# Two transformer layers: cross-attention, then top-two routed experts, over 64 sequences

A Trainium2 kernel in Tile, and a series of changes to it. Each change is traced through the code, then its result is given.

The residual of 64 sequences stays on chip in 16 tiles of four sequences each, and each attention layer runs as one software pipeline of `B + 5` iterations. In iteration `it`, the rounds (four in the first layer, two in the second) compute the row maxima of batch `it` and the exponentials of batch `it - 2`, `shift` serves batch `it - 1`, `values` serves batch `it - 3`, and the output projection finishes batch `it - 5`. Keys and values alternate between two buffers by group parity, and all PSUM work rotates through eight `bank` tiles. The `aside` objects interleave the router and the experts: the first layer scatters rows to DRAM and processes them in tiles of 256 rows, while the second layer applies gate shares to `hT` directly. Order comes from tracked tile dependencies, and in the first layer's loop PE, ScalarE, VectorE and GpSimd issue in the written order.

## The inputs

The reference program's inputs, by name, type and shape:

~~~text
x: float32 [64, 128, 128]
fside_BxSxS_0: float32 [64, 128, 128]
ctx_1024: float32 [64, 120, 128]
L0_xattn_Wq: float32 [128, 128]
L0_xattn_bq: float32 [128]
L0_xattn_Wk: float32 [128, 128]
L0_xattn_bk: float32 [128]
L0_xattn_Wv: float32 [128, 128]
L0_xattn_bv: float32 [128]
L0_xattn_Wp: float32 [128, 128]
L0_xattn_bp: float32 [128]
L0_ffn_wqkv: float32 [24, 128]
L0_ffn_w1: float32 [8, 704, 128]
L0_ffn_w2: float32 [8, 128, 352]
L1_xattn_W_q: float32 [128, 128]
L1_xattn_b_q: float32 [128]
L1_xattn_W_k: float32 [128, 128]
L1_xattn_b_k: float32 [128]
L1_xattn_W_v: float32 [128, 128]
L1_xattn_b_v: float32 [128]
L1_xattn_W_o: float32 [128, 128]
L1_xattn_b_o: float32 [128]
L1_ffn_Wg: float32 [8, 128]
L1_ffn_bg: float32 [8]
L1_ffn_W1: float32 [8, 64, 128]
L1_ffn_W2: float32 [8, 128, 64]
~~~

## The kernel

This version passes the check below. Parts that the changes do not touch are left out, as marked.

~~~python
from contextlib import ExitStack
import concourse.bass as bass
import concourse.tile as tile
from concourse import mybir
from concourse.masks import make_identity
from concourse._compat import with_exitstack
F32 = mybir.dt.float32
I32 = mybir.dt.int32
AF = mybir.ActivationFunctionType
ALU = mybir.AluOpType
AX = mybir.AxisListType
PSUM = bass.MemoryType.PSUM
ET = mybir.EngineType
ORDERED = {ET.PE, ET.Activation, ET.DVE, ET.Pool}
B = 64
GB = 4
NG = B // GB
S = 128
D = 128
H = 16
HD = 8
NV = 2
NS = 4
KF = 128
KC = 120
E = 8
ROW = D + E
F = 352
NF = 3
TT = 256
CAP = B * S + TT
NTL = (2 * B * S + E * (TT - 1)) // TT
GA = 10
NA = (2 * GA * GB * S - E * (TT - 1)) // TT
R = 64
EPS = 1e-5
SCALE = HD ** -0.5
BIG = 3.0e38
@with_exitstack
def transformer_kernel(ctx, tc, a, out):
    nc = tc.nc
    const = ctx.enter_context(tc.tile_pool(name="const", bufs=1))
    resid = ctx.enter_context(tc.tile_pool(name="resid", bufs=1))
    xg = []
    for g in range(NG):
        t = resid.tile([S, GB, D], F32, name=f"x_{g}", tag=f"x_{g}")
        xg.append(t)
    def load_x(g):
        nc.sync.dma_start(
            xg[g], a["x"][g * GB : (g + 1) * GB].rearrange("b p d -> p b d")
        )
# ... lines 52 to 54 left out
    ident = const.tile([128, 128], F32, name="ident")
    make_identity(nc, ident)
    power = const.tile([128, 1], F32, name="power")
    nc.vector.memset(power, -0.5)
    def load_const(name, shape, src):
        t = const.tile(shape, F32, name=f"c_{name}", tag=f"c_{name}")
        nc.sync.dma_start(t, src)
        return t
    def load_row(name, n):
        return load_const(name, [128, n], a[name].partition_broadcast(128))
    def attention_weights(p, names=("wq", "wk", "wv", "wo", "bq", "bk", "bv", "bo")):
        columns = {"bq": NS, "bk": NV, "bqf": 1}
        return {
            n: load_row(p + n, D) if n in ("bv", "bo")
            else load_const(p + n, [D, columns.get(n, D)], a[p + n])
            for n in names
        }
    l0 = attention_weights("a0_", ("wk", "bk"))
    kmask = load_const("kmask", [128, NV], a["kmask"])
    stat = ctx.enter_context(tc.tile_pool(name="stat", bufs=4))
    rows = ctx.enter_context(tc.tile_pool(name="rows", bufs=2))
    class Norm:
        def __init__(self, n):
            self.mv = const.tile([S, B, 2], F32, name=f"mv_{n}", tag=f"mv_{n}")
            self.rstd = const.tile([S, B], F32, name=f"rstd_{n}", tag=f"rstd_{n}")
            self.n = n
            self.halves = {}
        def stats(self, b):
            if self.n < 2:
                if b % GB == 0:
                    self.halves[b // GB] = stat.tile(
# ... lines 86 to 89 left out
            st = stat.tile([S, 6], F32, name="st", tag="st")
            nc.vector.bn_stats(st, xg[b // GB][:, b % GB, :])
            nc.vector.bn_aggr(self.mv[:, b, :], st)
        def alone(self, b0, b1, xn):
            for b in range(b0, b1):
                st = stat.tile([S, 6], F32, name="st", tag="st")
# ... lines 96 to 105 left out
        def put_together(self, g):
# ... lines 107 to 109 left out
            d = stat.tile([S, 2, GB], F32, name="d", tag="d")
# ... lines 111 to 131 left out
        def normed(self, g, pool=rows, bufs=2, width=D, xn=None, js=range(GB)):
            if xn is None:
                xn = pool.tile([S, GB, width], F32, name="xn", tag="xn", bufs=bufs)
            for j in js:
                b = g * GB + j
                nc.gpsimd.tensor_scalar(
                    xn[:, j, :D], xg[g][:, j, :], self.mv[:, b, 0:1], self.rstd[:, b : b + 1],
                    ALU.add, ALU.mult,
                )
            return xn
        def turned(self, made, pt, dst):
            for j in range(GB):
                nc.tensor.transpose(pt[:, j * S : (j + 1) * S], made[:, j, :D], ident)
            nc.scalar.copy(dst, pt)
    norms = [Norm(n) for n in range(4)]
    keep = ctx.enter_context(tc.tile_pool(name="keep", bufs=1))
    K2, VS, NM = [], [], []
    for s in range(2):
        k = keep.tile([128, NV, GB, KF + KC], F32, name=f"k2_{s}", tag=f"k2_{s}")
        K2.append(k)
        v = keep.tile([KF, GB, H // 2, 2, 32], F32, name=f"v_{s}", tag=f"v_{s}")
        VS.append([v])
        m = keep.tile([S, 2, 128], F32, name=f"nm_{s}", tag=f"nm_{s}")
        nc.vector.memset(m, 0.0)
        NM.append(m)
    def zeros_and_ones(v):
        nc.gpsimd.memset(v, 0.0)
        for i in range(2):
            nc.gpsimd.memset(v[:, :, :, i, 16 * i + HD : 16 * i + HD + 1], 1.0)
# ... lines 161 to 185 left out
    def attention(layer, w, norm, first, aside):
# ... lines 187 to 190 left out
        with ExitStack() as es:
            work = es.enter_context(tc.tile_pool(name=f"work{layer}", bufs=2))
            banks = es.enter_context(tc.tile_pool(name=f"banks{layer}", bufs=8, space=PSUM))
            k2 = [t[:, :, :, :nk] for t in K2]
            vs = [[cv[0][:n0]] for cv in VS]
            if first:
                for s in range(2):
                    v = work.tile([128, GB, H // 2, 2, 32], F32, name="vc", tag="vc")
# ... lines 199 to 202 left out
            def loads(g):
                n = KF if first else KC
                t = work.tile([D, GB, n], F32, name="kvT", tag="kvT")
                nc.sync.dma_start(t, a["fsideT" if first else "ctxT"][:, g * GB : (g + 1) * GB, :])
                src[g] = t
            def context_k(g):
                for v in range(NV):
                    nc.sync.dma_start(
                        k2[g % 2][:, v, :, KF:], a["ctx_k"][:, v, g * GB : (g + 1) * GB, :]
                    )
            def context_v(g):
                nc.sync.dma_start(
                    vs[g % 2][1].rearrange("k b h i w -> k b (h i w)"),
                    a["ctx_v"][:, g * GB : (g + 1) * GB, :],
                )
            def context(g):
                if first:
                    context_k(g)
                    context_v(g)
            def mtile():
                return banks.tile([128, 512], F32, name="bank", tag="bank")
            def prep_x(g):
                xnT = work.tile([D, GB * S], F32, name="xnT", tag="xnT", bufs=1)
                norm.turned(normed.pop(g), mtile(), xnT)
                xnTs[g] = xnT
                q4s[g] = work.tile([128, GB, NS, S], F32, name="q4", tag="q4", bufs=3 if first else 2)
                if not first:
                    qfs[g] = work.tile([128, GB, S], F32, name="qf", tag="qf")
# ... lines 231 to 247 left out
            def prep_k(g):
                keys_of(w, src[g], g, n0, mtile())
            def prep_heads(g):
                k4s[g] = work.tile([128, NS, GB, KC], F32, name="k4", tag="k4")
                for s in range(NS):
                    nc.vector.tensor_scalar(
                        k4s[g][:, s], k2[g % 2][:, s // 2], hmask[:, s : s + 1], None, ALU.mult
                    )
            def prep_v(g):
                values_of(w, src[g], g, n0, mtile())
            def prep_batch(j):
                if j == 0:
                    xnT = work.tile([D, GB * S], F32, name="xnT", tag="xnT", bufs=1)
                    xnTs[0] = xnT
                    q4s[0] = work.tile([128, GB, NS, S], F32, name="q4", tag="q4", bufs=3)
# ... lines 263 to 274 left out
            def prep(it, half):
                g, j = it // GB + 1, it % GB
                if not first:
                    if g == 1:
                        if (j, half) == (0, 0):
                            prep_k(1)
                            prep_v(1)
                        elif (j, half) == (0, 1):
                            prep_x(1)
                        elif j == 1:
                            prep_q(1, half)
                            if half:
                                prep_heads(1)
                    elif g < NG:
                        pieces = (
                            (), (lambda: prep_k(g), lambda: prep_heads(g)),
                            (lambda: prep_v(g), lambda: prep_x(g)),
                            (lambda: prep_q(g, 0), lambda: prep_q(g, 1)),
                        )[j]
                        if half < len(pieces):
                            pieces[half]()
                    return
                if half == 0 and it < GB - 1:
                    prep_batch(it + 1)
                if (it, half) == (0, 1):
                    prep_v(0)
                    norm_of(1)
                if (it, half) == (1, 1):
                    biased(0)
                if (it, half) == (2, 1):
                    prep_x(1)
                if (it, half) == (3, 0):
                    prep_q(1, 0)
                    prep_q(1, 1)
                if (j, half) == (3, 1):
                    if g + 1 < NG:
                        prep_x(g + 1)
                elif g >= NG:
                    return
                elif j == 0 and it:
                    prep_q(g, half)
                elif (j, half) == (2, 0):
                    prep_v(g)
                elif (j, half) == (2, 1):
                    prep_k(g)
# ... lines 320 to 324 left out
                def mm(u, s):
                    nc.tensor.matmul(
                        pa[:, u, :], lhsT=q4s[g][r, j, s, :], rhs=k2[g % 2][r, s // 2, j, :],
                        start=True, stop=True,
                    )
# ... lines 330 to 341 left out
                def reduce():
                    nc.vector.tensor_reduce(
                        nm[b % 2].rearrange("q i (a s) -> q a i s", s=16)[
                            :, 2 * ra + v : 2 * ra + v + len(slots) // 2, :, 0
                        ],
                        pa.rearrange("q (v i) k -> q v i k", i=2), AX.X, ALU.max, negate=True,
                    )
# ... lines 349 to 354 left out
                def mm(v):
                    nc.tensor.matmul(
                        pb[:n, v * 256 : (v + 1) * 256],
                        lhsT=k2[g % 2][r, v, j, k0 : k0 + n],
                        rhs=q4s[g][r, j, 2 * v : 2 * v + 2, :].rearrange("p s q -> p (s q)"),
                        start=True, stop=True,
                    )
                def exp():
                    nc.scalar.activation(ps_[b][:n, c, ra, :], pb[:n], AF.Exp, scale=SCALE)
# ... lines 364 to 374 left out
            def shift(b):
                g, j = divmod(b, GB)
                pm = mtile()[:, : 2 * S]
                for i in range(2):
                    nc.tensor.transpose(pm[:, i * S : (i + 1) * S], nm[b % 2][:, i, :], ident)
                for v in range(NV):
                    q = q4s[g][:, j, 2 * v : 2 * v + 2, :].rearrange("p i q -> p (i q)")
# ... lines 382 to 384 left out
            def values(b, v):
                g, j = divmod(b, GB)
                if v == 0:
                    pavs[b] = mtile()
                pav = pavs[b]
                p = ps_[b]
                for i in range(2):
                    for c, (_, n) in enumerate(chunks):
                        for ra in range(4):
                            nc.tensor.matmul(
                                pav[32 * ra : 32 * ra + 32, v * S : (v + 1) * S],
                                lhsT=vs[g % 2][c][:, j, 4 * v + ra, i, :],
                                rhs=p[:n, c, ra, (2 * v + i) * S : (2 * v + i + 1) * S],
                                start=(i == 0 and c == 0), stop=(i == 1 and c == nc_ - 1),
                            )
            def out1(b):
                ov = rows.tile([128, NV * S], F32, name="ov", tag="ov")
                nc.scalar.copy(ov, pavs.pop(b)[:, : NV * S])
                ots[b] = ov
            def out2(b):
                ov = ots.pop(b)
                pt = mtile()
                for v in range(NV):
                    nc.tensor.transpose(pt[:, v * 128 : (v + 1) * 128], ov[:, v * S : (v + 1) * S], ident)
                pt = pt[:, : NV * 128].rearrange("q (h w) -> q h w", w=16)
                rs = stat.tile([S, H], F32, name="rs", tag="rs")
                aside.probe = rs[0:1, 0:1]
                nc.vector.reciprocal(rs, pt[:, :, HD])
                o = rows.tile([S, H, HD], F32, name="o", tag="o")
                nc.vector.tensor_tensor(
                    o, pt[:, :, 0:HD], rs.unsqueeze(2).to_broadcast([S, H, HD]), ALU.mult
                )
                pts[b] = o
            def out3(b):
                pt = mtile()
                nc.tensor.transpose(pt[:, :S], pts.pop(b).rearrange("q h d -> q (h d)"), ident)
                oT = rows.tile([D, S], F32, name="oT", tag="oT")
                nc.scalar.copy(oT, pt[:, :S])
                oTs[b] = oT
            def out4(b):
                po = mtile()
                nc.tensor.matmul(po[:, :D], lhsT=oTs.pop(b), rhs=w["wo"], start=True, stop=True)
                pos_[b] = po
            def out5(b):
                xr = xg[b // GB][:, b % GB, :]
                nc.vector.tensor_tensor(xr, xr, pos_.pop(b)[:, :D], ALU.add)
                aside.made(b)
            def norm_of(g):
                if g < NG:
                    normed[g] = norm.normed(g)
                    biased(g)
            def biased(g):
                nc.gpsimd.tensor_tensor(
                    xg[g], xg[g], w["bo"].unsqueeze(1).to_broadcast([S, GB, D]), ALU.add
                )
            if first:
# ... lines 441 to 450 left out
            else:
                ps_[0] = work.tile([128, nc_, 4, 512], F32, name="p", tag="p")
# ... lines 453 to 460 left out
            for it in range(B + 5):
                def on(back, *steps):
                    b = it - back
                    if 0 <= b < B:
                        for f in steps:
                            f(b)
                def rounds(*which):
                    ba = it if it < B else None
                    bc = it - 2 if 0 <= it - 2 < B else None
                    for r in which:
                        if ba is not None or bc is not None:
                            round_(ba, bc, r)
                if first and it % GB == 2:
                    norm_of(it // GB + 2)
                if 2 <= it <= B + 1 and it - 2 not in ps_:
                    ps_[it - 2] = work.tile([128, nc_, 4, 512], F32, name="p", tag="p")
                if it % GB == 0 and 0 < it // GB + 1 < NG:
                    if it:
                        loads(it // GB + 1)
                vals = (lambda b: values(b, 0), lambda b: values(b, 1), out1)
                if first:
                    rounds(0)
                    on(5, out4)
                    on(1, shift)
                    on(5, out5)
                    aside.ahead(it)
                    aside.call(it, mtile)
                    rounds(1)
                    on(3, vals[0])
                    aside.call(it, mtile)
                    rounds(2)
                    on(3, *vals[1:])
                    if it % GB == 2 and it // GB + 1 < NG:
                        context(it // GB + 1)
                    prep(it, 0)
                    rounds(3)
                    on(4, out3)
                    on(3, out2)
                    prep(it, 1)
                    aside.end(it, work, mtile)
                else:
                    on(3, *vals)
                    rounds(0, 1)
                    aside.piece(mtile)
                    prep(it, 0)
                    on(4, out3)
                    on(3, out2)
                    on(5, out4)
                    aside.call(it, mtile)
                    prep(it, 1)
                    on(1, shift)
                    on(5, out5)
                    aside.ahead(it)
                    if it > GB and it % GB == 1:
                        norm_of(it // GB + 1)
                    aside.fetch_for(it)
                    aside.call(it, mtile)
                ps_.pop(it - 3, None)
                yield
            aside.rest(mtile)
    QM = 2 * GB
    order = const.tile([128, E], F32, name="order")
    for e in range(E):
        nc.vector.memset(order[:, e : e + 1], float(E - e))
    class Router:
        def __init__(self, pool, layer, norm, nlog, wr, logits, chosen, xnT_of, parts, when=(8, 9)):
            self.rp = pool
            self.norm, self.nlog, self.wr = norm, nlog, wr
            self.when, self.layer = when, layer
            self.logits, self.chosen, self.xnT_of, self.parts = logits, chosen, xnT_of, parts
            self.lg, self.rows, self.mtile, self.t = {}, {}, None, -1
            self.done, self.last, self.probe = 0, [], None
            self.gens = [self.back(), self.front(), self.sent()]
            self.due = [0, 0, 0]
        def call(self, probe, mtile):
            self.mtile, self.probe = mtile, probe
            self.t += 1
            for k, gen in enumerate(self.gens):
                if self.due[k] <= self.t:
                    self.due[k] = next(gen, 1 << 30)
        def rest(self, mtile):
            self.mtile = mtile
            self.t = 1 << 20
            while min(self.due) < 1 << 30:
                self.call(None, mtile)
        def sent(self):
            while self.last or min(self.due[:2]) < 1 << 30:
                if self.last:
                    self.last.pop(0)(self.probe)
                yield self.t + (2 if self.t < 2 * B else 1)
        def front(self):
            for q, gs in enumerate(self.parts):
                for u, g in enumerate(gs):
# ... lines 554 to 561 left out
                    if u == 0:
                        self.lg[q] = self.rp.tile([S, QM, 3 * E], F32, name="lg", tag="lg", bufs=2)[
# ... lines 564 to 568 left out
                    for j in range(GB):
                        nc.tensor.matmul(
                            pl[:, j * self.nlog : (j + 1) * self.nlog],
                            lhsT=xnT[:, j * S : (j + 1) * S], rhs=self.wr, start=True, stop=True,
                        )
                    nc.vector.tensor_copy(
# ... lines 575 to 588 left out
        def tl(self, name, n, w=E):
            return self.rp.tile([S, QM, w], F32, name=name, tag=name)[:, :n, :]
        def best(self, lg, n, l):
            tl = self.tl
            def wide(x):
                return x.to_broadcast([S, n, E])
            order_b = order.unsqueeze(1).to_broadcast([S, n, E])
            def first_at(l, m, name):
                eq = tl("eq", n)
                nc.vector.tensor_tensor(eq, l, wide(m), ALU.is_equal)
                nc.vector.tensor_tensor(eq, eq, order_b, ALU.mult)
                at = tl("at", n, 1)
                nc.vector.tensor_reduce(at, eq, AX.X, ALU.max)
                one = tl(name, n)
                nc.vector.tensor_tensor(one, order_b, wide(at), ALU.is_equal)
                return one
# ... lines 605 to 618 left out
            nc.vector.tensor_tensor(e2, m2, m1, ALU.subtract)
            nc.scalar.activation(e2, e2, AF.Exp)
            yield 0
            l += [one1, one2, e2]
        def shares(self, e2, n, of=1.0):
            s1, s2 = self.tl("s1", n, 1), self.tl("s2", n, 1)
            nc.vector.tensor_scalar(s1, e2, 1.0 / of, 1.0 / of, ALU.mult, ALU.add)
            nc.vector.reciprocal(s1, s1)
            nc.vector.tensor_tensor(s2, e2, s1, ALU.mult)
            return s1, s2
    def logits0(rt, mix, n, l):
        shape = [S, n, E, E]
        q = mix[:, :, 0:E].unsqueeze(3).to_broadcast(shape)
        k = mix[:, :, E : 2 * E].unsqueeze(2).to_broadcast(shape)
        v = mix[:, :, 2 * E : 3 * E].unsqueeze(2).to_broadcast(shape)
        p = rt.rp.tile([S, QM, E, E], F32, name="pp", tag="pp")[:, :n]
        r1, r2 = rt.tl("r1", n), rt.tl("r2", n)
        nc.gpsimd.tensor_tensor(p, q, k, ALU.mult)
        yield 0
        nc.vector.tensor_reduce(r1, p, AX.X, ALU.max)
        nc.gpsimd.tensor_tensor(p, p, r1.unsqueeze(3).to_broadcast(shape), ALU.subtract)
        yield 0
        nc.scalar.activation(p, p, AF.Exp)
        yield 0
        nc.vector.tensor_reduce(r1, p, AX.X, ALU.add)
        nc.gpsimd.tensor_tensor(p, p, v, ALU.mult)
        yield 0
        nc.vector.tensor_reduce(r2, p, AX.X, ALU.add)
        yield 0
        nc.vector.reciprocal(r1, r1)
        nc.vector.tensor_tensor(r2, r2, r1, ALU.mult)
        l.append(r2)
    def logits1(rt, lg, n, l):
        nc.vector.tensor_tensor(lg, lg, bg.unsqueeze(1).to_broadcast([S, n, E]), ALU.add)
        l.append(lg)
        yield 0
    hbm = ctx.enter_context(tc.tile_pool(name="hbm", bufs=1, space=bass.MemoryType.DRAM))
    xs = hbm.tile([E * CAP, ROW], F32, name="xs", tag="xs")
    ys = hbm.tile([NTL * TT, D], F32, name="ys", tag="ys")
    place = ctx.enter_context(tc.tile_pool(name="place", bufs=1))
    at = place.tile([S, B, 2], I32, name="at", tag="at")
    posns = place.tile([S, 2, B], F32, name="posns", tag="posns")
    chosen = place.tile([S, 2, B, E], F32, name="chosen", tag="chosen")
    spacer = place.tile([1, 1], F32, name="spacer", tag="spacer")
    zero = place.tile([S, 2, ROW], F32, name="zero", tag="zero")
    nc.vector.memset(zero, 0.0)
    filled = []
    DEEP = 4
    scatters, spare = [], []
    def scatter(probe, j, k, xn):
        if probe is None:
            nc.gpsimd.memset(spacer, 0.0)
        else:
            nc.gpsimd.tensor_copy(spacer, probe)
        s = nc.gpsimd.indirect_dma_start(
            xs, bass.IndirectOffsetOnAxis(at[:, j, k : k + 1], 0), xn, None
        )
        if scatters:
            tc.declare_no_dep(
                s.ins, group="scatters", keep=[scatters[-DEEP].ins] if len(scatters) >= DEEP else [],
                reason="rows of their own",
            )
        tc.add_to_no_dep_group("scatters", s.ins)
        scatters.append(s)
    def dispatch(rt, q0, n, made, one1, one2, e2):
        m = rt.tl("m", n)
        nc.vector.tensor_tensor(m, one1, one2, ALU.add)
        two = [rt.tl(f"share{k}", n) for k in range(2)]
        for k, (one, share) in enumerate(zip((one1, one2), rt.shares(e2, n))):
            nc.gpsimd.tensor_copy(chosen[:, k, q0 : q0 + n, :], one)
            nc.gpsimd.tensor_tensor(two[k], one, share.to_broadcast([S, n, E]), ALU.mult)
        for u, xn in enumerate(made):
            part = slice(u * GB, u * GB + GB)
            nc.gpsimd.tensor_tensor(xn[:, :, D:], two[0][:, part, :], two[1][:, part, :], ALU.add)
        yield 0
        pm = rt.mtile()[:, : 2 * n * E].rearrange("p (u q e) -> p u q e", u=2, e=E)
        for u, w in enumerate((upper, ones)):
            nc.tensor.matmul(
                pm[:, u].rearrange("p q e -> p (q e)"), lhsT=w, rhs=m.rearrange("p q e -> p (q e)"),
                start=True, stop=True,
            )
        counts = rt.rp.tile([S, 2, E, QM], F32, name="counts", tag="counts")[:, :, :, :n]
        nc.vector.tensor_copy(counts, pm.rearrange("p u q e -> p u e q"))
        yield 0
        sums = rt.rp.tile([S, 1 + E * QM], F32, name="sums", tag="sums")[:, : 1 + E * n]
        nc.vector.memset(sums[:, 0:1], 0.0)
        flat = rt.rp.tile([S, E * QM], F32, name="flat", tag="flat")[:, : E * n]
# ... lines 706 to 711 left out
        start = rt.rp.tile([S, E], F32, name="start", tag="start")
        nc.vector.tensor_tensor(start, filled[-1] if filled else first_row, low[:, :, 0], ALU.subtract)
        after = place.tile([S, E], F32, name=f"filled_{q0}", tag=f"filled_{q0}")
        nc.vector.tensor_tensor(after, start, high[:, :, n - 1], ALU.add)
        filled.append(after)
        yield 0
        row = rt.rp.tile([S, E, QM], F32, name="row", tag="row")[:, :, :n]
        nc.vector.tensor_tensor(row, low, counts[:, 0], ALU.add)
        nc.vector.tensor_tensor(row, row, start.unsqueeze(2).to_broadcast([S, E, n]), ALU.add)
        yield 0
        for k, one in enumerate((one1, one2)):
# ... lines 723 to 728 left out
    rp = ctx.enter_context(tc.tile_pool(name="route", bufs=1))
    until_tiles = ctx.enter_context(ExitStack())
    lists_ = until_tiles.enter_context(tc.tile_pool(name="lists", bufs=1))
    back = place.tile([S, B, 2], I32, name="back", tag="back")
    def small(name, shape, dt=F32):
        return lists_.tile(shape, dt, name=name, tag=name)
    TILES = {}
    U = CAP // TT
    ROUND = 1.5 * 2**23
    row_number = lists_.tile([128, 1], F32, name="row_number", tag="row_number")
    def value(ap, most):
        return nc.values_load(
            ap, engines=(ET.SP,), min_val=0, max_val=most,
            skip_runtime_bounds_check_because="it is clamped where it is made",
        )
    def tiles_before(top, name, more):
# ... lines 745 to 750 left out
        nc.vector.tensor_tensor(
            used, count.unsqueeze(2).to_broadcast(shape), steps256.unsqueeze(1).to_broadcast(shape),
            ALU.is_gt,
        )
        nc.vector.tensor_reduce(nt, used, AX.X, ALU.add)
        return nt
    def summed(nt, name):
        begin = small(f"begin_{name}", [S, 1 + E])
        nc.vector.memset(begin[:, 0:1], 0.0)
        nc.vector.tensor_tensor_scan(begin[:, 1:], nt, zero[:, 0, :E], 0.0, ALU.add, ALU.add)
        return begin
# ... lines 762 to 887 left out
    SLOTS = 5
    READY = []
    def tile_stage(work, mtile):
# ... lines 891 to 893 left out
        def slot(t):
            if t % SLOTS < 3:
                s = work.tile([128, GB, NS, S], F32, name="q4", tag="q4", bufs=3)
                return s.rearrange("p b s q -> p (b s q)")
            s = work.tile([128, GB, H // 2, 2, 32], F32, name="vc", tag="vc")
            return s.rearrange("p b h i w -> p (b h i w)")
        def fetch(t):
# ... lines 901 to 925 left out
            w_of[t], x_of[t], share_of[t], y_of[t] = w, x, share, y
        def zeros(e):
            r = value(TILES["top"][:, e : e + 1], E * CAP - TT)
            z = nc.sync.dma_start(xs[bass.ds(r, TT)].rearrange("(h p) d -> p h d", p=S), zero)
            tc.declare_no_dep(z.ins, group="scatters", reason="rows of no token")
            tc.add_to_no_dep_group("scatters", z.ins)
        def turn(t):
            x = x_of.pop(t)
            pt = mtile()[:, :TT]
            for h in range(2):
                nc.tensor.transpose(pt[:, h * S : (h + 1) * S], x[:, h, :], ident)
            nc.scalar.copy(xT_of[t], pt)
        def hidden(t):
            w, xT = w_of[t], xT_of.pop(t)
            p = work.tile([128, 2, 4, 512], F32, name="p", tag="p").rearrange("p c a n -> p (c a n)")
# ... lines 941 to 970 left out
        def first_results(t):
# ... lines 972 to 974 left out
            if step == 0:
                y = work.tile([D, GB, KF], F32, name="kvT", tag="kvT")
# ... lines 977 to 1007 left out
        def between(t):
# ... lines 1009 to 1020 left out
            if t == NA:
                kvT = work.tile([D, GB, KF], F32, name="kvT", tag="kvT")
                kvT = kvT.rearrange("d b k -> d (b k)")[:, : GB * KC]
                kvT = kvT.rearrange("d (b k) -> d b k", b=GB)
                nc.sync.dma_start(kvT, a["ctxT"][:, 0:GB, :])
                probes[0] = kvT
            if t == NA + 4:
# ... lines 1028 to 1036 left out
        for t in range(NTL):
# ... lines 1038 to 1042 left out
            if t + 3 < NTL:
                if t + 3 == NA:
                    assert len(filled) == NG // 2 and not zeros_left
                    while "b" not in TILES:
                        next(aside0.steps)
# ... lines 1048 to 1052 left out
    class Ahead:
        def ahead(self, it):
            for b in range(*((4, 8), (8, 12), (12, 13), (13, 14))[it] if it < 4 else (it + 10, it + 11)):
                if b < B:
                    self.lead(b)
    class Aside0(Ahead):
        def __init__(self):
            parts = [(2 * k, 2 * k + 1) for k in range(NG // 2)]
            self.steps, self.probe = lists(), None
            self.router = Router(rp, 0, norms[1], 3 * E, wr0, logits0, dispatch, self.xnT_of, parts)
        def xnT_of(self, g):
            return self.router.rp.tile([D, GB * S], F32, name="xnT", tag="xnT", bufs=1)
        def lead(self, b):
            norms[0].stats(b)
            if b % GB == GB - 1:
                norms[0].roots(b + 1 - GB, b + 1)
        def begin(self):
            self.xn = rows.tile([S, GB, D], F32, name="xn", tag="xn", bufs=2)
            norms[0].alone(0, 1, self.xn)
            norms[0].alone(1, GB, self.xn)
        def normed(self, j):
            return self.xn
        def made(self, b):
            norms[1].stats(b)
        def call(self, it, mtile):
            self.router.call(self.probe, mtile)
            next(self.steps, None)
        def end(self, it, work, mtile):
            for t in range(2 * (it - GB), 2 * (it - GB) + 2):
                if 0 <= t < NTL:
                    nc.sync.dma_start(
                        ys[t * TT : (t + 1) * TT].rearrange("(h p) d -> p h d", p=S), zero[:, :, :D]
                    )
            if it == B - 2:
                self.tiles = tile_stage(work, mtile)
            if it >= B - 2:
                next(self.tiles)
        def rest(self, mtile):
            for _ in self.tiles:
                pass
    wr0 = const.tile([D, 3 * E], F32, name="c_wqkvT", tag="c_wqkvT")
    aside0 = Aside0()
    steps = attention(0, l0, norms[0], True, aside0)
    next(steps)
    l0.update(attention_weights("a0_", ("wq", "bq")))
    hmask = load_const("hmask", [128, NS], a["hmask"])
    next(steps)
    l0.update(attention_weights("a0_", ("wv", "bv")))
    smask = load_const("smask", [128, NV], a["smask"])
    load_x(1)
    next(steps)
    l0.update(attention_weights("a0_", ("wo", "bo")))
    for g in range(2, 4):
        load_x(g)
    nc.sync.dma_start(wr0, a["wqkvT"])
    upper = load_const("upper", [128, 128], a["upper"])
    ones = load_const("ones", [128, 128], a["ones"])
    first_row = load_row("first_row", E)
    spare.append(
        nc.sync.dma_start(xs[E * CAP - TT :].rearrange("(h p) d -> p h d", p=S), zero)
    )
    aside0.begin()
    zeros_and_ones(VS[1][0])
    next(steps)
    begin.close()
    for g in range(4, NG):
        load_x(g)
    l1 = attention_weights("a1_", ("wq", "wk", "wv", "wo", "bq", "bqf", "bk", "bv", "bo"))
    wr1 = load_const("wgT", [D, E], a["wgT"])
    bg = load_row("bg", E)
    lw1 = load_const("lw1T", [D, E * R], a["lw1T"])
    nc.sync.dma_start(row_number, a["row_number"])
    steps256 = load_row("steps256", CAP // TT)
    tiles = load_const("tiles", [1, NA], a["tiles"])
    select = load_const("select", [128, 4, 128], a["select"])
    lw2 = load_const("lw2T", [128, 4, D], a["lw2T"].rearrange("(c p) d -> p c d", p=128))
    with tc.manual_schedule(engines=ORDERED):
        for _ in range(B - 2):
            next(steps)
    with tc.manual_schedule(engines=ORDERED | {ET.SP}):
        for _ in steps:
            pass
    until_tiles.close()
    class Aside1:
        def __init__(self, pool):
            self.pool, self.got, self.b = pool, {}, 2 * GB
            self.xnTs, self.gates, self.ready = {}, [], []
            for k in range(2):
                t = pool.tile([S, QM, 32], F32, name=f"gates_{k}", tag=f"gates_{k}")
                nc.gpsimd.memset(t, 0.0)
                self.gates.append(t)
            parts = [(2 * k, 2 * k + 1) for k in range(GA // 2)] + [(g,) for g in range(GA, NG)]
            self.router = Router(
                rp, 1, norms[3], E, wr1, logits1, self.weigh, self.xnT_of, parts, (8.5, 9.5)
            )
            self.work = self.experts()
        def fetch(self, n):
            for b in range(self.b, min(self.b + n, B)):
                if b % 2 == 0:
                    self.got[b // 2] = self.pool.tile([S, 2, 2, D], F32, name="yb", tag="yb", bufs=4)
# ... lines 1153 to 1159 left out
        def lead(self, b):
            if b % 2 == 0:
                j, y = b % GB, self.got.pop(b // 2)
                x = xg[b // GB][:, j : j + 2, :]
                for k in range(2):
                    nc.gpsimd.tensor_tensor(x, x, y[:, k], ALU.add)
            norms[2].stats(b)
            if b % GB == GB - 1:
                norms[2].roots(b + 1 - GB, b + 1)
        def made(self, b):
            norms[3].stats(b)
        def ahead(self, it):
            for b in ((), (8,), (9,), (10,), (11,), ())[it] if it < 6 else (it + 6,):
                if b < B:
                    self.lead(b)
        def fetch_for(self, it):
            self.fetch(2 if it == 0 else 1)
        def xnT_of(self, g):
            self.xnTs[g] = self.pool.tile([D, GB * S], F32, name="xnT", tag="xnT", bufs=3)
            return self.xnTs[g]
        def weigh(self, rt, q0, n, made, one1, one2, e2):
            t = self.gates[0]
            self.gates.reverse()
            for one, s in zip((one1, one2), rt.shares(e2, n, 2.0)):
                nc.vector.tensor_tensor(one, one, s.to_broadcast([S, n, E]), ALU.mult)
            nc.vector.tensor_tensor(t[:, :n, :E], one1, one2, ALU.add)
            for u in range(n // GB):
                self.ready.append((q0 // GB + u, t[:, u * GB : u * GB + GB, :]))
            yield 0
        def experts(self):
            for g in range(NG):
                while not self.ready:
                    yield
                of, gates = self.ready.pop(0)
                assert of == g
                pt = self.mtile()[:, :S]
                nc.tensor.transpose(pt, gates.rearrange("p b e -> p (b e)"), ident)
                gT = self.pool.tile([128, S], F32, name="gT", tag="gT", bufs=1)
                nc.scalar.copy(gT, pt)
                xnT = self.xnTs.pop(g)
                hT = self.pool.tile([128, 4, GB * S], F32, name="h1", tag="h1", bufs=1)
                for c in range(4):
                    ph = self.mtile()
                    nc.tensor.matmul(
                        ph, lhsT=lw1[:, c * 128 : (c + 1) * 128], rhs=xnT, start=True, stop=True
                    )
                    nc.scalar.activation(hT[:, c, :], ph, AF.Gelu)
                yield
                pg = [self.mtile().rearrange("p (c t) -> p c t", c=4) for _ in range(GB)]
                for c in range(4):
                    for j in range(GB):
                        r = slice(32 * j, 32 * j + 32)
                        nc.tensor.matmul(
                            pg[j][:, c, :], lhsT=select[r, c, :], rhs=gT[r, :], start=True, stop=True
                        )
                for j in range(GB):
                    h = hT[:, :, j * S : (j + 1) * S]
                    nc.vector.tensor_tensor(h, h, pg[j], ALU.mult)
                yield
                for j0 in range(0, GB, 2):
                    po = self.mtile()[:, : 2 * D].rearrange("p (j d) -> p j d", j=2)
                    for j in range(2):
                        for c in range(4):
                            nc.tensor.matmul(
                                po[:, j, :], lhsT=hT[:, c, (j0 + j) * S : (j0 + j + 1) * S],
                                rhs=lw2[:, c, :], start=(c == 0), stop=(c == 3),
                            )
                    x = xg[g][:, j0 : j0 + 2, :]
                    nc.vector.tensor_tensor(x, x, po, ALU.add)
                    if j0:
                        nc.sync.dma_start(
                            out[g * GB : (g + 1) * GB].rearrange("b p d -> p b d"), xg[g]
                        )
                    yield
        def call(self, it, mtile):
            self.router.call(None, mtile)
        def piece(self, mtile):
            self.mtile = mtile
            next(self.work, None)
        def rest(self, mtile):
            self.mtile = mtile
            while next(self.work, self) is not self:
                for _ in range(3):
                    self.router.call(None, mtile)
    with ExitStack() as es:
        aside1 = Aside1(es.enter_context(tc.tile_pool(name="yb", bufs=1)))
# ... lines 1246 to 1248 left out
def _laid_out(inp):
    import numpy as np
    A = {k: np.asarray(v) for k, v in inp.items()}
    def moved(w):
        w = w.reshape(-1, NV, 4, 2 * HD)[:, ::-1]
        return w.transpose(0, 2, 1, 3).reshape(-1, D)
    heads = np.arange(D).reshape(4, NV, 2, HD)
    hm, km, sm = (np.zeros((D, n), np.float32) for n in (NS, NV, NV))
    for v in range(NV):
        km[heads[:, 1 - v].ravel(), v] = 1.0
        sm[np.arange(4) * 32 + 16 * v, v] = 1.0
        for i in range(2):
            hm[heads[:, 1 - v, i].ravel(), 2 * v + i] = 1.0
# ... lines 1262 to 1264 left out
    o["ctxT"] = c.transpose(2, 0, 1)
    k = moved(c.reshape(B * KC, D)).reshape(B, KC, 1, D)
    o["ctx_k"] = np.where(km.T > 0, k, sm.T).transpose(3, 2, 0, 1)
    v = np.zeros((B, KC, H // 2, 2, 32), np.float32)
    for i in range(2):
        v[:, :, :, i, 16 * i : 16 * i + HD] = c.reshape(B, KC, H // 2, 2, HD)[:, :, :, i]
        v[:, :, :, i, 16 * i + HD] = 1.0
    o["ctx_v"] = v.reshape(B, KC, H * 32).transpose(1, 0, 2)
    o["hmask"], o["kmask"], o["smask"] = hm, km, sm
    for p, l, names, tr in (
        ("a0_", "L0_xattn_", ("Wq", "bq", "Wk", "bk", "Wv", "bv", "Wp", "bp"), False),
        ("a1_", "L1_xattn_", ("W_q", "b_q", "W_k", "b_k", "W_v", "b_v", "W_o", "b_o"), True),
    ):
        wq, bq, wk, bk, wv, bv, wo, bo = (A[l + n] for n in names)
        if tr:
            wq, wk, wv, wo = wq.T, wk.T, wv.T, wo.T
        o[p + "wq"], o[p + "wk"] = moved(wq), moved(wk)
        o[p + "bq"] = np.where(hm > 0, moved(bq).T, np.float32(0.0))
        if tr:
            o[p + "bqf"] = moved(bq).T
        o[p + "bk"] = np.where(km > 0, moved(bk).T, sm)
        o[p + "wv"], o[p + "bv"] = wv, bv
        o[p + "wo"], o[p + "bo"] = wo, bo
    o["wqkvT"] = A["L0_ffn_wqkv"].T
    w1 = np.zeros((E, D, 2, NF * 128), np.float32)
    w1[..., :F] = A["L0_ffn_w1"].reshape(E, 2, F, D).transpose(0, 3, 1, 2)
    w2 = np.zeros((E, NF * 128, D), np.float32)
    w2[:, :F] = A["L0_ffn_w2"].transpose(0, 2, 1)
    w12 = np.concatenate(
        [w1.reshape(E, D, 2, NF, 128).transpose(0, 1, 3, 2, 4).reshape(E, D, NF, 256),
         w2.reshape(E, NF, 128, D).transpose(0, 2, 1, 3)], axis=3,
    )
    o["w12"] = w12.reshape(E, D, NF * 384)
    o["upper"] = np.triu(np.ones((128, 128), np.float32), 1)
    o["ones"] = np.ones((128, 128), np.float32)
    o["steps256"] = np.arange(CAP // TT, dtype=np.float32) * TT
    t = np.zeros((4, 32, 4, 2, 64), np.float32)
    for e in range(E):
        t[:, e, e // 2, e % 2, :] = 1.0
    o["select"] = t.reshape(128, 4, 128)
    o["tiles"] = np.arange(NA, dtype=np.float32).reshape(1, -1)
    o["row_number"] = np.arange(1, 129, dtype=np.float32).reshape(-1, 1)
    o["first_row"] = np.arange(E, dtype=np.float32) * CAP
    o["wgT"] = A["L1_ffn_Wg"].T
    o["bg"] = A["L1_ffn_bg"]
    o["lw1T"] = A["L1_ffn_W1"].transpose(2, 0, 1).reshape(D, E * R)
    o["lw2T"] = A["L1_ffn_W2"].transpose(0, 2, 1).reshape(E * R, D)
    return {k: np.ascontiguousarray(v) for k, v in o.items()}
def kernel(**inputs):
    import concourse.bacc as _bacc
    from concourse.bass_utils import run_bass_kernel_spmd as _run
    nc = _bacc.Bacc("TRN2", target_bir_lowering=False, num_devices=1)
    arrays, args = {}, {}
    for name, v in _laid_out(inputs).items():
        arrays[f"in_{name}"] = v
        args[name] = nc.dram_tensor(
            f"in_{name}", v.shape, mybir.dt.from_np(v.dtype), kind="ExternalInput"
        ).ap()
    out = nc.dram_tensor("out_x", (B, S, D), F32, kind="ExternalOutput").ap()
# ... lines 1324 to 1328 left out
~~~

## The check

Each version is built for the chip and then run in the instruction-level simulator with its race detector on. The run must end, and the outputs must be finite and agree with the reference within bounds. A version can fail by a data race (a PSUM bank conflict among them), a semaphore race, a deadlock, NaN or inf, wrong values, a read of memory that it has not written, or a refusal by the build. The simulator fills memory that was never written with NaN and refuses most reads of bytes that still belong to an earlier tile. Tile gives a tile its slot at its first write; tiles of one tag take their slots in the order in which the code first writes them, while other ready work may be reordered; a deadlock over slots is found when the kernel is built.

## Change 1, to the kernel above

~~~diff
--- before.py
+++ after.py
@@ -479,21 +479,18 @@
                         loads(it // GB + 1)
                 vals = (lambda b: values(b, 0), lambda b: values(b, 1), out1)
                 if first:
-                    rounds(0)
+                    rounds(0, 1)
                     on(5, out4)
                     on(1, shift)
                     on(5, out5)
                     aside.ahead(it)
                     aside.call(it, mtile)
-                    rounds(1)
-                    on(3, vals[0])
-                    aside.call(it, mtile)
-                    rounds(2)
-                    on(3, *vals[1:])
+                    on(3, *vals)
                     if it % GB == 2 and it // GB + 1 < NG:
                         context(it // GB + 1)
                     prep(it, 0)
-                    rounds(3)
+                    aside.call(it, mtile)
+                    rounds(2, 3)
                     on(4, out3)
                     on(3, out2)
                     prep(it, 1)
~~~

In the first layer's loop, the change issues rounds 0 and 1 together before `out4`, all of `vals` together, and rounds 2 and 3 together after `prep(it, 0)` and the second `aside.call`. Two things are to be checked: whether `context` refills `vs` only after both `values` calls that read the older group, and whether the `bank` tiles can still be released in the order the ordered engines need them.

At `it = 4m + 2`, `context(m + 1)` writes `k2[(m + 1) % 2]` from column `KF` on and `vs[(m + 1) % 2][1]`, which held group `m - 1`. `values` then runs for batch `4m - 1`, the last of group `m - 1`, and `on(3, *vals)` issues both halves before the `context` line. The rounds of this iteration take batches `4m + 2` and `4m`, both in group `m`, so `rounds(2, 3)` after the refill read the other parity. The refill is traced behind both old readers and waits for them.

`banks` has 8 slots, taken in written order. Two printed tiles outlive their step. `pos_[b]` lasts from `out4` to `out5`, with one tile of `shift` between. `pavs[b]` lasts from `values(b, 0)` to `out1`, and these now stand next to each other with no `mtile()` call between. The router's `pm` is copied to `counts` before its `yield`. The rounds keep their order 0, 1, 2, 3, and `values` reads `ps_[it - 3]`, filled one iteration earlier. Neither of the two printed holds grows, so the last reader of each is issued before its slot's reuse.

Verdict: it passes the check.

Result: the version passed the check.

## Change 2, on top of change 1

~~~diff
--- before.py
+++ after.py
@@ -652,6 +652,7 @@
     hbm = ctx.enter_context(tc.tile_pool(name="hbm", bufs=1, space=bass.MemoryType.DRAM))
     xs = hbm.tile([E * CAP, ROW], F32, name="xs", tag="xs")
     ys = hbm.tile([NTL * TT, D], F32, name="ys", tag="ys")
+    shares_ = [hbm.tile([128, S], F32, name=f"shares_{k}", tag=f"shares_{k}") for k in range(2)]
     place = ctx.enter_context(tc.tile_pool(name="place", bufs=1))
     at = place.tile([S, B, 2], I32, name="at", tag="at")
     posns = place.tile([S, 2, B], F32, name="posns", tag="posns")
@@ -1121,7 +1122,8 @@
     nc.sync.dma_start(row_number, a["row_number"])
     steps256 = load_row("steps256", CAP // TT)
     tiles = load_const("tiles", [1, NA], a["tiles"])
-    select = load_const("select", [128, 4, 128], a["select"])
+    again = const.tile([1, 2], F32, name="again", tag="again")
+    nc.vector.memset(again, 0.0)
     lw2 = load_const("lw2T", [128, 4, D], a["lw2T"].rearrange("(c p) d -> p c d", p=128))
     with tc.manual_schedule(engines=ORDERED):
         for _ in range(B - 2):
@@ -1191,8 +1193,19 @@
                 assert of == g
                 pt = self.mtile()[:, :S]
                 nc.tensor.transpose(pt, gates.rearrange("p b e -> p (b e)"), ident)
-                gT = self.pool.tile([128, S], F32, name="gT", tag="gT", bufs=1)
+                share = self.pool.tile([128, 4, GB * S], F32, name="share", tag="share", bufs=1)
+                gT = share[:, 3, :S]
                 nc.scalar.copy(gT, pt)
+                there = shares_[g % 2]
+                nc.sync.dma_start(there, gT)
+                share = self.pool.tile([128, 4, GB * S], F32, name="share", tag="share", bufs=1)
+                for i in range(2):
+                    for c in range(4):
+                        nc.sync.dma_start(
+                            share[64 * i : 64 * i + 64, c, :].rearrange("p (j t) -> p j t", j=GB),
+                            there.rearrange("(j e) t -> e j t", e=32)[2 * c + i]
+                            .unsqueeze(0).to_broadcast([64, GB, S]),
+                        )
                 xnT = self.xnTs.pop(g)
                 hT = self.pool.tile([128, 4, GB * S], F32, name="h1", tag="h1", bufs=1)
                 for c in range(4):
@@ -1201,17 +1214,12 @@
                         ph, lhsT=lw1[:, c * 128 : (c + 1) * 128], rhs=xnT, start=True, stop=True
                     )
                     nc.scalar.activation(hT[:, c, :], ph, AF.Gelu)
+                nc.scalar.activation(again[:, 1:2], again[:, 0:1], AF.Exp)
                 yield
-                pg = [self.mtile().rearrange("p (c t) -> p c t", c=4) for _ in range(GB)]
                 for c in range(4):
-                    for j in range(GB):
-                        r = slice(32 * j, 32 * j + 32)
-                        nc.tensor.matmul(
-                            pg[j][:, c, :], lhsT=select[r, c, :], rhs=gT[r, :], start=True, stop=True
-                        )
-                for j in range(GB):
-                    h = hT[:, :, j * S : (j + 1) * S]
-                    nc.vector.tensor_tensor(h, h, pg[j], ALU.mult)
+                    (nc.gpsimd if c < 2 else nc.vector).tensor_tensor(
+                        hT[:, c, :], hT[:, c, :], share[:, c, :], ALU.mult
+                    )
                 yield
                 for j0 in range(0, GB, 2):
                     po = self.mtile()[:, : 2 * D].rearrange("p (j d) -> p j d", j=2)
@@ -1295,10 +1303,6 @@
     o["upper"] = np.triu(np.ones((128, 128), np.float32), 1)
     o["ones"] = np.ones((128, 128), np.float32)
     o["steps256"] = np.arange(CAP // TT, dtype=np.float32) * TT
-    t = np.zeros((4, 32, 4, 2, 64), np.float32)
-    for e in range(E):
-        t[:, e, e // 2, e % 2, :] = 1.0
-    o["select"] = t.reshape(128, 4, 128)
     o["tiles"] = np.arange(NA, dtype=np.float32).reshape(1, -1)
     o["row_number"] = np.arange(1, 129, dtype=np.float32).reshape(-1, 1)
     o["first_row"] = np.arange(E, dtype=np.float32) * CAP
~~~

The second layer's gate shares now go through the DRAM tiles `shares_` into a broadcast tile `share`, replacing the `select` matmuls, and an `Exp` on `again` follows the `Gelu` calls. Two things are to be checked: whether each row `2 * c + i` read from `there` lands on the matching expert's rows of `hT`, and whether the second `share` tile's first write waits for the store of `gT`.

The transpose of `gates` has 4 * 32 rows, so row `32 * j + e` of `gT` is the share of expert `e` in sequence `j`. `there.rearrange("(j e) t -> e j t", e=32)[2 * c + i]` picks expert `2 * c + i` as `[j, t]` and repeats it over partitions `64 * i` to `64 * i + 63` of `share[:, c, :]`. Row `64 * i + r` of `hT[:, c, :]` comes from column `128 * c + 64 * i + r` of `lw1`, laid out as `E * R` with `R = 64`, which is expert `2 * c + i` too. Columns are `j * S + t` on both sides. The rows match.

Tag `share` has one slot. The first tile's accessors are `nc.scalar.copy(gT, pt)` and the store to `there`. Its release depends on both, and the second tile takes the slot at its first load, behind that release. Each load also reads `there`, a tracked tile, so it waits for the store itself. The four multiplies are issued before the next group asks for the slot. `again[:, 0:1]` stays 0, so the `Exp` writes 1 every time.

Verdict: it passes the check.

Result: the version passed the check.

## Change 3, on top of change 2

~~~diff
--- before.py
+++ after.py
@@ -1198,7 +1198,6 @@
                 nc.scalar.copy(gT, pt)
                 there = shares_[g % 2]
                 nc.sync.dma_start(there, gT)
-                share = self.pool.tile([128, 4, GB * S], F32, name="share", tag="share", bufs=1)
                 for i in range(2):
                     for c in range(4):
                         nc.sync.dma_start(
~~~

The change drops the second `share` allocation, so the broadcast loads write the same tile whose slice `share[:, 3, :S]` is `gT`. Two things are to be checked: whether the load into `share[:, 3, :]` is ordered after the store that reads `gT`, and whether every broadcast load from `there` is ordered after that store has landed.

`gT` is `share[:, 3, :S]`, 128 partitions by 128 columns, and `nc.sync.dma_start(there, gT)` reads it. The two loads with `c = 3` write `share[0:64, 3, :]` and `share[64:128, 3, :]`, 512 columns each, and so cover all of `gT`. Store and loads name the same tile, so its access history holds a read followed by an overlapping write, and the two loads wait for the store's semaphore. The wait is what orders them, since sharing the sync queue would not.

All eight loads take their source from `there`, the DRAM tile that the store writes. Each is a tracked read after write. The Trainium skill, page "DMA: Bandwidth & Descriptors", states that once the full completion increment has arrived the data has landed, so no load sees an old row. The loads read experts 0 to 7 in each of four blocks of 32 rows, all inside the 128 stored rows. The store two groups later writes the same `shares_` tile and waits for these reads. The next `share` takes the single slot after the four multiplies.

Verdict: it passes the check.

Result: the version passed the check.

## Change 4, to the kernel above

~~~diff
--- before.py
+++ after.py
@@ -487,6 +487,8 @@
                     aside.call(it, mtile)
                     rounds(1)
                     on(3, vals[0])
+                    if it % GB == 2 and it // GB + 1 < NG:
+                        context(it // GB + 1)
                     aside.call(it, mtile)
                     rounds(2)
                     on(3, *vals[1:])
~~~

The change adds a call of `context(it // GB + 1)` between `values(b, 0)` and the second `aside.call`, and keeps the existing call after `values(b, 1)`. Two things are to be checked: whether the `k2` columns from `KF` on have no reader left in the older group when `context_k` writes them, and whether `values(b, 1)` reads its own group's data from `vs[g % 2][1]`.

At `it = 4m + 2` the added line calls `context_k(m + 1)`, which writes `k2[(m + 1) % 2]` from column `KF` on, where group `m - 1` was. The last batch of that group, `4m - 1`, was `ba` in iteration `4m - 1` and `bc` in iteration `4m + 1`. The rounds now take batches `4m + 2` and `4m`, both in group `m`. The `k2` columns have no old reader left.

`values` in this iteration has `b = 4m - 1`, so `g = m - 1` and `j = 3`. `values(b, 0)` is issued before the added line and reads its own `vs[g % 2][1]`. `context_v(m + 1)` then fills the same buffer, because `m + 1` and `m - 1` have one parity. `values(b, 1)` is issued after it. Tracking follows the written order, so there is no race: the second half waits for the new data. Its weights multiply the context values of batch `4m + 7` over 120 of 248 keys. The 1.0 columns of `ctx_v` are equal in every batch, so sums stay finite. With `m` from 1 to 14, batches 3, 7, ..., 55 come out wrong.

Verdict: it gives wrong values.

Result: the version gave wrong values.

~~~text
output 0 (64, 128, 128): relative error 3.446e-01 (under 2e-2 is asked for); farthest at (27, 58, 10): -5.391781330108643 for 7.6076273918151855
~~~

## Change 5, on top of change 2

~~~diff
--- before.py
+++ after.py
@@ -1198,7 +1198,6 @@
                 nc.scalar.copy(gT, pt)
                 there = shares_[g % 2]
                 nc.sync.dma_start(there, gT)
-                share = self.pool.tile([128, 4, GB * S], F32, name="share", tag="share", bufs=1)
                 for i in range(2):
                     for c in range(4):
                         nc.sync.dma_start(
@@ -1303,6 +1302,10 @@
     o["upper"] = np.triu(np.ones((128, 128), np.float32), 1)
     o["ones"] = np.ones((128, 128), np.float32)
     o["steps256"] = np.arange(CAP // TT, dtype=np.float32) * TT
+    t = np.zeros((4, 32, 4, 2, 64), np.float32)
+    for e in range(E):
+        t[:, e, e // 2, e % 2, :] = 1.0
+    o["select"] = t.reshape(128, 4, 128)
     o["tiles"] = np.arange(NA, dtype=np.float32).reshape(1, -1)
     o["row_number"] = np.arange(1, 129, dtype=np.float32).reshape(-1, 1)
     o["first_row"] = np.arange(E, dtype=np.float32) * CAP
~~~

The change loads the broadcast shares into the same `share` tile that holds `gT`, and puts the `select` array back among the inputs that `_laid_out` returns. Two things are to be checked: whether an input `select` that no instruction reads is accepted by the build and the run, and whether the load that overwrites `gT` is ordered after the store to `there`.

`kernel` walks the items of `_laid_out(inputs)` and declares each as `nc.dram_tensor(f"in_{name}", ...)` of kind `ExternalInput`, with its array stored in `arrays`. `select` becomes one such tensor of 128 * 4 * 128 F32 values, 256 KiB of HBM. The version it starts from already removed `load_const("select", ...)` and the matmuls that used it. The tensor therefore takes no slot in SBUF or PSUM and adds no dependency. A race needs two accesses and an unwritten read needs a read, and a declared input without instructions supplies neither. It is only data that the host fills.

The store reads `gT`, which is `share[:, 3, :S]`. The loads with `c = 3` write `share[:64, 3, :]` and `share[64:, 3, :]`, which overlap it in the same tile, so each waits for that earlier read to finish. These loads also read `there`, which the store writes, and so do the six loads into `c = 0` to `c = 2`. All eight wait for the store's completion, by which time `gT` has been read in full and 128 rows have landed.

Verdict: it passes the check.

Result: the version passed the check.

## Change 6, on top of change 2

~~~diff
--- before.py
+++ after.py
@@ -1122,7 +1122,7 @@
     nc.sync.dma_start(row_number, a["row_number"])
     steps256 = load_row("steps256", CAP // TT)
     tiles = load_const("tiles", [1, NA], a["tiles"])
-    again = const.tile([1, 2], F32, name="again", tag="again")
+    again = const.tile([1, 1], F32, name="again", tag="again")
     nc.vector.memset(again, 0.0)
     lw2 = load_const("lw2T", [128, 4, D], a["lw2T"].rearrange("(c p) d -> p c d", p=128))
     with tc.manual_schedule(engines=ORDERED):
@@ -1214,7 +1214,7 @@
                         ph, lhsT=lw1[:, c * 128 : (c + 1) * 128], rhs=xnT, start=True, stop=True
                     )
                     nc.scalar.activation(hT[:, c, :], ph, AF.Gelu)
-                nc.scalar.activation(again[:, 1:2], again[:, 0:1], AF.Exp)
+                nc.scalar.activation(again, again, AF.Exp)
                 yield
                 for c in range(4):
                     (nc.gpsimd if c < 2 else nc.vector).tensor_tensor(
~~~

The change shrinks `again` to one element and makes the `Exp` after the `Gelu` calls read and write that same element. Two things are to be checked: whether the value held in `again` stays finite over the `NG` groups that `experts` processes, and whether an activation whose output is its own input is ordered correctly after the previous one.

`again` is one element, set to 0 by `nc.vector.memset(again, 0.0)` before the layer loops and never reset in `experts`. The line `nc.scalar.activation(again, again, AF.Exp)` stands inside `for g in range(NG)`, with `NG = 64 // 4 = 16`, so it runs sixteen times on its own last result. The first four passes give 1, then 2.718, then 15.15, then about 3.8 million. F32 ends near 3.4e38, which an exponential reaches at an argument of 88.7. The fifth pass, for `g = 4`, takes the exponential of 3.8 million and writes inf. The value does not stay finite.

The second place holds. Each pass reads and writes the same tracked tile, so it is ordered behind the pass before it, and it reads its element before writing it. That order makes each pass after the first start from the previous exponential and not from the 0.

The inf is written into `again` in the fifth group. On a chip no result would suffer, because `again` is a scratch element that feeds neither `hT` nor `out`, but the check refuses this nonfinite write of the activation.

Verdict: it produces NaN or inf.

Result: the version produced NaN or inf.

~~~text
NonfiniteError: dt.float32@again_277_set:[[1, 1], [1, 1]]_acted has 1 nonfinite elements, 100%
~~~

## Change 7, on top of change 1

~~~diff
--- before.py
+++ after.py
@@ -479,7 +479,7 @@
                         loads(it // GB + 1)
                 vals = (lambda b: values(b, 0), lambda b: values(b, 1), out1)
                 if first:
-                    rounds(0, 1)
+                    rounds(0)
                     on(5, out4)
                     on(1, shift)
                     on(5, out5)
~~~

The change replaces `rounds(0, 1)` with `rounds(0)` in the first layer's loop and leaves the later `rounds(2, 3)` as it is. Two things are to be checked: whether `nm[b % 2]` holds every slot's maximum for batch `b` when `shift` transposes it, and whether every part of `ps_[b]` that `values` reads has been written by an `exp`.

`nm[b % 2]` is one of two tiles that `nc.vector.memset(m, 0.0)` fills before the loop, and `reduce` overwrites the slots of its own round. With `rounds(0)` and `rounds(2, 3)`, `round_(ba, bc, 1)` is called in no iteration of this layer. The slots of round 1 keep 0.0, so `shift` at `it = 1` transposes written memory that lacks those maxima. That is a fault, but a defined read, and the run goes on.

`ps_[0]` is a new `p` tile, taken at `it = 2` for batch 0. Each `exp` writes one part `ps_[b][:n, c, ra, :]`, and two chunks with four values of `ra` make eight parts, shared out over rounds 0 to 3 of that iteration. The parts of round 1 have no `exp`. At `it = 3`, `values(0, 0)` loops over both chunks and `range(4)` and passes `p[:n, c, ra, ...]` of all eight parts to `nc.tensor.matmul`. The matmul for a part of round 1 reads bytes of `p` that nothing wrote. A chip would multiply whatever SBUF held there.

Verdict: it reads memory that it has not written, or goes out of bounds.

Result: the version read memory that it had not written, or went out of bounds.

~~~text
RuntimeError: Attempt to read data for sbuf tensor p_402 (id: 94) accessed memory that's uninitialized
~~~

## Change 8, on top of change 2

~~~diff
--- before.py
+++ after.py
@@ -1198,7 +1198,6 @@
                 nc.scalar.copy(gT, pt)
                 there = shares_[g % 2]
                 nc.sync.dma_start(there, gT)
-                share = self.pool.tile([128, 4, GB * S], F32, name="share", tag="share", bufs=1)
                 for i in range(2):
                     for c in range(4):
                         nc.sync.dma_start(
@@ -1214,7 +1213,7 @@
                         ph, lhsT=lw1[:, c * 128 : (c + 1) * 128], rhs=xnT, start=True, stop=True
                     )
                     nc.scalar.activation(hT[:, c, :], ph, AF.Gelu)
-                nc.scalar.activation(again[:, 1:2], again[:, 0:1], AF.Exp)
+                nc.scalar.activation(again, again, AF.Exp)
                 yield
                 for c in range(4):
                     (nc.gpsimd if c < 2 else nc.vector).tensor_tensor(
~~~

The change loads the broadcast shares into the tile that holds `gT`, and makes the `Exp` after the `Gelu` calls read and write the whole of `again` in place. Two things are to be checked: whether the load over `share[:, 3, :]` is ordered after the store that reads `gT`, and whether the values in `again` stay finite through all `NG` groups.

`nc.sync.dma_start(there, gT)` reads `share[:, 3, :S]`, and the loads with `c = 3` write both halves of `share[:, 3, :]` in the same tile. That is a tracked write after read. The loads also take `there` as their source, the DRAM tile that the store writes, so all eight wait for its completion. By then `gT` has been read. This place holds.

`again` is `[1, 2]`, both elements 0 after `nc.vector.memset(again, 0.0)`. `nc.scalar.activation(again, again, AF.Exp)` runs once for each `g` in `range(NG)`, 16 times, and each run is ordered behind the one before because it reads what that one wrote. Both elements therefore go 0, 1, 2.718, 15.15, 3.8 million through four groups. In the fifth group, `g = 4`, the exponential of 3.8 million lies far beyond the F32 limit, which an argument of 88.7 already reaches. Both elements become inf in that write. `hT` and `out` take nothing from `again`, so a chip would deliver the same output, but the simulator refuses the nonfinite result.

Verdict: it produces NaN or inf.

Result: the version produced NaN or inf.

~~~text
NonfiniteError: dt.float32@again_277_set:[[2, 1], [1, 2]]_acted has 2 nonfinite elements, 100%
~~~
